# A change to a kernel

A Trainium2 kernel in Tile. Each change is traced through the code before it is run; then its result is given, and at the end why.

## The inputs

The reference program's inputs, by name, type and shape:

~~~text
x: float32 [512, 512]
src: int32 [16896]
dst: int32 [16896]
edge_type_2: int32 [16896]
L0_gnn_Wq: float32 [512, 512]
L0_gnn_bq: float32 [512]
L0_gnn_Wk: float32 [512, 512]
L0_gnn_bk: float32 [512]
L0_gnn_Wv: float32 [512, 512]
L0_gnn_bv: float32 [512]
L0_gnn_Wo: float32 [512, 512]
L0_gnn_bo: float32 [512]
L0_gnn_W1: float32 [512, 1024]
L0_gnn_b1: float32 [1024]
L0_gnn_W2: float32 [1024, 512]
L0_gnn_b2: float32 [512]
L0_gnn_g1: float32 [512]
L0_gnn_be1: float32 [512]
L0_gnn_g2: float32 [512]
L0_gnn_be2: float32 [512]
L1_gnn_lin_W: float32 [512, 512]
L1_gnn_lin_b: float32 [512]
L1_gnn_lin_a: float32 [512]
L1_gnn_conv_W1: float32 [2, 512, 512]
L1_gnn_conv_b1: float32 [2, 512]
L1_gnn_conv_a: float32 [2]
L1_gnn_conv_W2: float32 [2, 512, 512]
L1_gnn_conv_b2: float32 [2, 512]
L1_gnn_bn_gamma: float32 [2, 512]
L1_gnn_bn_beta: float32 [2, 512]
L2_gnn_W: float32 [512, 512]
L2_gnn_b: float32 [512]
L3_gnn_basis1: float32 [30, 512, 512]
L3_gnn_att1: float32 [2, 30]
L3_gnn_gate_w1: float32 [2, 512, 1]
L3_gnn_root1: float32 [512, 512]
L3_gnn_bias1: float32 [512]
L3_gnn_basis2: float32 [30, 512, 512]
L3_gnn_att2: float32 [2, 30]
L3_gnn_gate_w2: float32 [2, 512, 1]
L3_gnn_root2: float32 [512, 512]
L3_gnn_bias2: float32 [512]
~~~

## The kernel

This version passes the check below.

~~~python
from contextlib import ExitStack
import concourse.bass as bass
import concourse.tile as tile
from concourse import mybir
from concourse.masks import make_identity
from concourse._compat import with_exitstack
F32 = mybir.dt.float32
F16 = mybir.dt.float16
I32 = mybir.dt.int32
F32R = mybir.dt.float32r
AF = mybir.ActivationFunctionType
ALU = mybir.AluOpType
AX = mybir.AxisListType
P = 128
N = 512
D = 512
T = N // P
E = 16896
NCH = E // P
H = 8
HD = D // H
NB = 30
KB = NB * T
RB = 4
G = 16
FEW = 4095
LESS = 2.0 ** -12
MARGIN = 2
SIGNED = (14, 27, 27, 27)
AHEAD = 4
EPS = 1e-5
SLOPE = 0.01
HALF = 1984 * LESS
ROUND = 1.5 * 2.0 ** 23
BQ, BK, B1, CB1, CB2, GAM, BET, GW1, GW2, NCOL = 0, 4, 8, 16, 24, 32, 40, 48, 56, 64
CA, AT1, AT2, NSC = 0, 2, 62, 122
ROWS = ["bv", "bo", "g1", "be1", "b2", "g2", "be2", "lin_b", "lin_a", "l2_b", "bias1", "bias2"]
class Stream:
    def __init__(self, loads, ahead):
        self.loads, self.tiles, self.at, self.ahead = loads, [], 0, ahead
        self.start(ahead)
    def start(self, upto):
        while len(self.tiles) < min(upto, len(self.loads)):
            self.tiles.append(self.loads[len(self.tiles)]())
    def take(self):
        self.at += 1
        self.start(self.at + self.ahead - 1)
        return self.tiles[self.at - 1]
@with_exitstack
def gnn_kernel(ctx: ExitStack, tc: tile.TileContext, out: bass.AP, a: dict):
    nc = tc.nc
    const = ctx.enter_context(tc.tile_pool(name="const", bufs=1))
    small = ctx.enter_context(tc.tile_pool(name="small", bufs=2))
    work = ctx.enter_context(tc.tile_pool(name="work", bufs=1))
    wpool = ctx.enter_context(tc.tile_pool(name="w", bufs=3))
    rpool = ctx.enter_context(tc.tile_pool(name="rows", bufs=5))
    spool = ctx.enter_context(tc.tile_pool(name="sums", bufs=2))
    bpool = ctx.enter_context(tc.tile_pool(name="basis", bufs=AHEAD))
    pbas = ctx.enter_context(tc.tile_pool(name="pbas", bufs=1, space=bass.MemoryType.PSUM))
    edges = ExitStack()
    psum = [edges.enter_context(tc.tile_pool(name="psum", bufs=1, space=bass.MemoryType.PSUM))]
    turn = [["ao", "ao", "ps"], 0]
    def bank(tag):
        return psum[-1].tile([P, 512], F32, tag=tag, name=tag, bufs={"cnt": 2, "ao": 2, "ps": 1, "acc": 4, "pr": 2, "pg": 1}[tag])
    def ps():
        turn[1] += 1
        return bank(turn[0][turn[1] % len(turn[0])])
    def big(tag):
        return work.tile([P, T, 512], F32, tag=tag, name="big" + tag)
    def nat(ap):
        return ap.rearrange("(k p) f -> p k f", p=P)
    ep = edges.enter_context(tc.tile_pool(name="edges", bufs=1))
    op = edges.enter_context(tc.tile_pool(name="onehot", bufs=6))
    raw = ExitStack()
    rp = raw.enter_context(tc.tile_pool(name="raw", bufs=1))
    idx = rp.tile([P, 3, P], I32, name="idx")
    idx2 = rp.tile([NCH - P, 3, P], I32, name="idx2")
    for i, name in enumerate(("dst", "src", "edge_type_2")):
        nc.sync.dma_start(idx[:, i, :], a[name][0:P * P].rearrange("(c p) -> c p", p=P))
        nc.sync.dma_start(idx2[:, i, :], a[name][P * P:E].rearrange("(c p) -> c p", p=P))
    x = const.tile([P, T, D], F32, name="x")
    nc.scalar.dma_start(x, nat(a["x"]))
    cols = const.tile([P, NCOL], F32, name="cols")
    nc.gpsimd.dma_start(cols, a["cols"])
    scal = const.tile([P, NSC], F32, name="scal")
    nc.gpsimd.dma_start(scal, a["scal"].to_broadcast([P, NSC]))
    ident = const.tile([P, P], F32, name="ident")
    make_identity(nc, ident)
    it = rp.tile([P, N], I32, name="it")
    nc.gpsimd.iota(it, pattern=[[1, N]], base=0, channel_multiplier=0)
    Bc = [const.tile([P, T, N], F32, name=f"Bc{r}") for r in range(2)]
    zero = ep.tile([P, 512], F16, name="zero")
    nc.gpsimd.memset(zero, 0.0)
    def w_load(ap, queue=nc.gpsimd):
        def load():
            t = wpool.tile([P, T, 512], F32, tag="w", name="w")
            queue.dma_start(t, nat(ap))
            return t
        return load
    weights = Stream(
        [w_load(a[n], nc.sync) for n in ("Wq", "Wk", "Wv")] + [w_load(a["Wo"])]
        + [w_load(a["W1"][:, 512 * i:512 * i + 512]) for i in range(2)]
        + [w_load(a["W2"][512 * i:512 * i + 512, :]) for i in range(2)]
        + [w_load(a["lin_WT"])]
        + [w_load(a[n][l]) for l in range(2) for n in ("conv_W1T", "conv_W2T")]
        + [w_load(a[n]) for n in ("l2_W", "root1", "root2")],
        2,
    )
    def row_load(i):
        def load():
            t = rpool.tile([P, 512], F32, tag="row", name="row")
            nc.gpsimd.dma_start(t, a["rows"][i:i + 1, :].to_broadcast([P, 512]))
            return t
        return load
    rows = Stream([row_load(i) for i in range(len(ROWS))], 4)
    def basis_load(l, n, g):
        def load():
            t = bpool.tile([KB, RB, 512], F32, tag="basis", name="basis")
            of = a[f"basis{l + 1}"].rearrange("b (q n j g) o -> (b q) n j g o", q=T, j=4, g=RB)
            nc.sync.dma_start(t, of[:, n, :, g, :])
            return t
        return load
    bases = Stream([basis_load(l, n, g) for l in range(2) for n in range(P // G) for g in range(RB)], 0)
    bases.ahead = AHEAD
    dram = ctx.enter_context(tc.tile_pool(name="dram", bufs=1, space=bass.MemoryType.DRAM))
    summed = [dram.tile([P // G, P, 512], F32, name=f"summed{l}") for l in range(2)]
    wide = [const.tile([P, 64], F32, name=f"wide{l}") for l in range(2)]
    sums = []
    def basis_step(n=1):
        for _ in range(n):
            if bases.at == 2 * P // RB:
                return
            l, at = divmod(bases.at, P // RB)
            t = bases.take()
            n, g = divmod(at, RB)
            if g == 0:
                sums[:] = [pbas.tile([P, 512], F32, tag="bas", name="bas")]
            for j in range(4):
                tc.keep_in_program_order(nc.tensor.matmul(
                    sums[0][32 * j:32 * j + 32, :], lhsT=wide[l][:KB, 24 - 8 * g:56 - 8 * g],
                    rhs=t[:, j, :], start=(g == 0), stop=(g == RB - 1)))
            if g == RB - 1:
                o = spool.tile([P, 512], F32, tag="sums", name="sums")
                nc.scalar.copy(o, sums[0])
                nc.scalar.dma_start(summed[l][n], o)
    def wrel_load(l, r):
        def load():
            t = late.tile([P, T, 512], F32, tag="wrel", name="wrel", bufs=2)
            of = summed[l].rearrange("n (x m) o -> (n x) m o", m=2 * T)
            nc.gpsimd.dma_start(t, of[:, T * r:T * r + T, :])
            return t
        return load
    eps = const.tile([P, 1], F32, name="eps")
    nc.vector.memset(eps, EPS)
    ones = const.tile([P, 1], F32, name="ones")
    nc.vector.memset(ones, 1.0)
    def select():
        vi = rp.tile([P, NB], I32, name="vi")
        nc.gpsimd.iota(vi, pattern=[[-T, NB]], base=0, channel_multiplier=1)
        qi = rp.tile([P, T], I32, name="qi")
        nc.gpsimd.iota(qi, pattern=[[1, T]], base=0, channel_multiplier=0)
        v = rp.tile([P, NB], F32, name="v")
        nc.vector.tensor_copy(v, vi)
        q4 = rp.tile([P, T], F32, name="q4")
        nc.vector.tensor_copy(q4, qi)
        low = rp.tile([P, NB], F32, name="low")
        nc.vector.tensor_scalar(low, v, 0.0, None, op0=ALU.is_ge)
        sel = rp.tile([P, NB], F32, name="sel")
        nc.vector.scalar_tensor_tensor(sel, v, float(T - 1), low, op0=ALU.is_le, op1=ALU.mult)
        pick = rp.tile([P, 5, NB], F32, name="pick")
        nc.vector.tensor_mul(pick[:, 0, :], v, sel)
        att = scal[:, AT1:AT1 + 4 * NB].rearrange("p (x b) -> p x b", b=NB)
        nc.vector.tensor_mul(pick[:, 1:5, :], att, sel[:, None, :].to_broadcast([P, 4, NB]))
        got = rp.tile([P, 5], F32, name="got")
        nc.vector.tensor_reduce(got, pick, AX.X, ALU.add)
        isq = rp.tile([P, T], F32, name="isq")
        nc.vector.tensor_scalar(isq, q4, got[:, 0:1], None, op0=ALU.is_equal)
        for l in range(2):
            nc.gpsimd.memset(wide[l], 0.0)
            for r in range(2):
                at = 1 + 2 * l + r
                nc.vector.tensor_scalar(wide[l][:, 24 + T * r:24 + T * r + T], isq, got[:, at:at + 1], None,
                                        op0=ALU.mult)
    def product(p, pairs):
        for i, (lhsT, rhs) in enumerate(pairs):
            nc.tensor.matmul(p, lhsT=lhsT, rhs=rhs, start=(i == 0), stop=(i == len(pairs) - 1))
    def ts(i):
        return slice(i * P, (i + 1) * P)
    def flip(src, s, dst=None):
        p = ps()
        for k in range(T):
            nc.tensor.transpose(p[:, ts(k)], src[:, s, ts(k)], ident)
        p = p.rearrange("q (k n) -> q k n", k=T)
        if dst is None:
            return p
        nc.scalar.copy(dst[:, :, ts(s)], p)
    def stat(name, n=1):
        return small.tile([P, n], F32, name=name, bufs=3)
    def stats(v):
        st = stat("st", 6)
        nc.vector.bn_stats(st, v)
        mv = stat("mv", 2)
        nc.vector.bn_aggr(mv, st)
        sd = stat("sd")
        nc.scalar.activation(sd, mv[:, 1:2], AF.Sqrt, bias=eps)
        rstd = stat("rstd")
        nc.vector.reciprocal(rstd, sd)
        return mv[:, 0:1], rstd
    def norm_relu(to, v):
        mean, rstd = stats(v)
        nm = stat("nm")
        nc.vector.tensor_scalar(nm, mean, rstd, -1.0, op0=ALU.mult, op1=ALU.mult)
        nc.scalar.activation(to, v, AF.Relu, bias=nm, scale=rstd)
    def norm_affine(v, g, b):
        mean, rstd = stats(v)
        nc.vector.scalar_tensor_tensor(v, v, mean, g, op0=ALU.subtract, op1=ALU.mult)
        nc.vector.scalar_tensor_tensor(v, v, rstd, b, op0=ALU.mult, op1=ALU.add)
    Cl = const.tile([P, T, N], F32, name="Cl")
    mask = const.tile([P, T, N], F16, name="mask")
    deg = const.tile([P, T], F32, name="deg")
    share = NCH // T
    span = [(max(0, share * t - MARGIN), min(NCH, share * t + share + MARGIN)) for t in range(T)]
    tiles_of = [[t for t in range(T) if span[t][0] <= c < span[t][1]] for c in range(NCH)]
    iot = ep.tile([P, N], F16, name="iot")
    nc.vector.tensor_copy(iot, it)
    key = ep.tile([P, 4, NCH], F32, name="key")
    p = ps()
    pk = p[:, :3 * NCH].rearrange("p (i c) -> p i c", i=3)
    for ix, c0 in ((idx, 0), (idx2, P)):
        n = ix.shape[0]
        kn = rp.tile([n, 3, P], F32, name=f"kn{c0}")
        nc.vector.tensor_copy(kn, ix)
        for i in range(3):
            nc.tensor.transpose(pk[:, i, c0:c0 + n], kn[:, i, :], ident[:n, :n])
    nc.vector.tensor_copy(key[:, 0:2, :], pk[:, 0:2, :])
    nc.vector.tensor_scalar(key[:, 2, :], pk[:, 2, :], 0.0, LESS, op0=ALU.is_equal, op1=ALU.max)
    nc.vector.tensor_scalar(key[:, 3, :], key[:, 1, :], -1.0, 0.5, op0=ALU.mult, op1=ALU.add)
    made = {}
    made["h"], made["hT"] = big("A"), big("B")
    for t in range(T):
        norm_relu(made["h"][:, t, :], x[:, t, :])
    for t in range(T):
        flip(made["h"], t, made["hT"])
    lim = rp.tile([P, 2, NCH], F32, name="lim")
    for c0 in range(NCH):
        if c0 and tiles_of[c0] == tiles_of[c0 - 1]:
            continue
        c1 = next((c for c in range(c0, NCH) if tiles_of[c] != tiles_of[c0]), NCH)
        nc.gpsimd.memset(lim[:, 0, c0:c1], float(P * tiles_of[c0][0]))
        nc.gpsimd.memset(lim[:, 1, c0:c1], float(P * tiles_of[c0][-1] + P))
    stray = ep.tile([P, NCH], F32, name="stray")
    flag = const.tile([1, 1], I32, name="flag")
    few = const.tile([1, 1], I32, name="few")
    def look_for_strays():
        over = rp.tile([P, NCH], F32, name="over")
        nc.vector.tensor_tensor(stray, key[:, 0, :], lim[:, 0, :], ALU.is_lt)
        nc.vector.tensor_tensor(over, key[:, 0, :], lim[:, 1, :], ALU.is_ge)
        nc.vector.tensor_add(stray, stray, over)
        some = rp.tile([P, 1], F32, name="some")
        nc.vector.tensor_reduce(some, stray, AX.X, ALU.max)
        p = ps()
        nc.tensor.matmul(p[0:1, 0:1], lhsT=some, rhs=ones, start=True, stop=True)
        nc.vector.tensor_copy(flag, p[0:1, 0:1])
    nc.gpsimd.memset(mask, 0.0)
    strayed = dram.tile([2, P, T * N], F32, name="strayed")
    def count_strays():
        far = ep.tile([P, 3, NCH], F32, name="far")
        for r in range(2):
            nc.vector.scalar_tensor_tensor(far[:, r, :], key[:, 0, :], 1.0, stray, op0=ALU.add, op1=ALU.mult)
            kind = small.tile([P, N], F32, name="u")
            nc.vector.tensor_scalar(kind[:, :NCH], key[:, 2, :], 1.0, None, op0=(ALU.is_equal, ALU.not_equal)[r])
            nc.vector.tensor_mul(far[:, r, :], far[:, r, :], kind[:, :NCH])
            nc.vector.memset(Bc[r], 0.0)
        nc.vector.tensor_scalar(far[:, 2, :], key[:, 1, :], 1.0, None, op0=ALU.add)
        nc.vector.tensor_scalar(far, far, -1.0, None, op0=ALU.add)
        with tc.For_i(0, NCH, 1):
            hs = op.tile([P, N], F16, name="hs")
            nc.vector.tensor_scalar(hs, iot, far[:, 2, 0:1], None, op0=ALU.is_equal)
            for t in range(T):
                for r in range(2):
                    hd = op.tile([P, 2 * P], F16, name="hd")
                    nc.vector.tensor_scalar(hd[:, :P], iot[:, ts(t)], far[:, r, 0:1], None, op0=ALU.is_equal)
                    p = bank("ps")
                    nc.tensor.matmul(p, lhsT=hd[:, :P], rhs=hs, start=True, stop=True)
                    nc.vector.tensor_add(Bc[r][:, t, :], Bc[r][:, t, :], p)
            step = small.tile([P, N], F32, name="u")[:, :3 * (NCH - 1)].rearrange("p (i c) -> p i c", i=3)
            nc.vector.tensor_copy(step, far[:, :, 1:])
            nc.vector.tensor_copy(far[:, :, :NCH - 1], step)
        for t in range(T):
            some = small.tile([P, N], F32, name="u")
            nc.vector.tensor_add(some, Bc[0][:, t, :], Bc[1][:, t, :])
            nc.vector.tensor_scalar(mask[:, t, :], some, 0.0, None, op0=ALU.is_gt)
        for r in range(2):
            nc.gpsimd.dma_start(strayed[r], Bc[r].rearrange("p t n -> p (t n)"))
    def project_T(at, tag, name):
        w = weights.take()
        o = made[name] = big(tag)
        for m in range(T):
            p = ps()
            product(p, [(w[:, k, ts(m)], made["hT"][:, k, :]) for k in range(T)])
            nc.scalar.activation(o[:, m, :], p, AF.Identity, bias=cols[:, at + m:at + m + 1])
            yield
    def project_v():
        w = weights.take()
        v = made["v"] = big("E")
        bv = rows.take()
        for t in range(T):
            p = ps()
            product(p, [(made["hT"][:, k, ts(t)], w[:, k, :]) for k in range(T)])
            nc.vector.tensor_add(v[:, t, :], p, bv)
            yield
    signed = [{c0 + i for i in range(c1 - c0) if (i + 1) * SIGNED[t] // (c1 - c0) > i * SIGNED[t] // (c1 - c0)}
              for t, (c0, c1) in enumerate(span)]
    bank_of = {}
    for t in range(T):
        for c in range(*span[t]):
            bank_of.setdefault(c, 0 if c in signed[t] else 1)
    in_bank = [[[c for c in range(*span[t]) if bank_of[c] == b] for b in range(2)] for t in range(T)]
    assert all(len(cs) <= 31 for pair in in_bank for cs in pair)
    kept = {}
    def chunk(c, t, cnt):
        b = bank_of[c]
        if c in kept:
            hd, hs, first = kept.pop(c)
        else:
            first = tiles_of[c][0]
            both = len(tiles_of[c]) == 2
            w = P * len(tiles_of[c])
            hd = op.tile([P, 2 * P], F16, name="hd", tag="hd2" if both else "hd", bufs=4 if both else 6)
            nc.vector.tensor_scalar(hd[:, :w], iot[:, P * first:P * first + w], key[:, 0, c:c + 1],
                                    key[:, 2, c:c + 1], op0=ALU.is_equal, op1=ALU.mult)
            hs = op.tile([P, N], F16, name="hs", tag="hs2" if both else "hs", bufs=4 if both else 6)
            if b == 0:
                nc.scalar.activation(hs, iot, AF.Sign, bias=key[:, 3, c:c + 1])
            else:
                nc.vector.tensor_scalar(hs, iot, key[:, 1, c:c + 1], None, op0=ALU.is_equal)
            if both:
                kept[c] = hd, hs, first
        nc.tensor.matmul(cnt[b], lhsT=hd[:, ts(t - first)], rhs=hs,
                         start=(c == in_bank[t][b][0]), stop=(c == in_bank[t][b][-1]))
    def counted(t, cnt):
        left = ep.tile([P, N + 1], F32, name="left")
        nc.scalar.copy(left[:, 1:], cnt[0])
        nc.scalar.activation(left[:, 0:1], cnt[0][:, N - 1:N], AF.Copy, scale=-1.0)
        nc.scalar.copy(Bc[1][:, t, :], cnt[1])
        nc.vector.tensor_sub(Bc[0][:, t, :], cnt[0], left[:, :N])
        nc.vector.scalar_tensor_tensor(mask[:, t, :], cnt[1], 0.0, mask[:, t, :], op0=ALU.is_gt, op1=ALU.max)
        nc.vector.scalar_tensor_tensor(mask[:, t, :], Bc[0][:, t, :], 0.0, mask[:, t, :], op0=ALU.is_gt, op1=ALU.max)
    def typed(t, rest):
        for b in range(2):
            v, u = Bc[b][:, t, :], rest[b][:, t, :]
            tc.keep_in_program_order(
                nc.vector.tensor_scalar(u, v, (0.5, 1.0)[b], -HALF, op0=ALU.mult, op1=ALU.add))
            nc.vector.tensor_scalar(v, u, ROUND, -ROUND, op0=ALU.add, op1=ALU.add)
            nc.vector.tensor_sub(u, u, v)
        nc.vector.tensor_add(rest[0][:, t, :], rest[0][:, t, :], rest[1][:, t, :])
        nc.vector.tensor_add(Bc[0][:, t, :], Bc[0][:, t, :], Bc[1][:, t, :])
        nc.vector.tensor_scalar(Bc[1][:, t, :], rest[0][:, t, :], 1 / LESS, 2 * HALF / LESS, op0=ALU.mult, op1=ALU.add)
    def transposed(t):
        total = small.tile([P, N], F32, name="u")
        nc.vector.tensor_add(total, Bc[0][:, t, :], Bc[1][:, t, :])
        loops = small.tile([P, N], F32, name="z")
        nc.scalar.activation(loops, total, AF.Copy, accum_out=deg[:, t:t + 1])
        p = ps()
        for s in range(T):
            nc.tensor.transpose(p[:, ts(s)], total[:, ts(s)], ident)
        nc.scalar.copy(Cl[:, :, ts(t)], p.rearrange("p (s n) -> p s n", s=T))
        nc.vector.tensor_add(Cl[:, t, ts(t)], Cl[:, t, ts(t)], ident)
    NH = N // 2
    ao = {}
    pool = []
    def heads():
        for q in range(2):
            for b in range(2):
                for i in range(2):
                    yield 4 * q + 2 * b + i, 2 * q + i, b
    def tree(sc, to, op_):
        half = pool[0].tile([P, H // 2, NH], F32, name="half", bufs=1)
        nc.vector.tensor_tensor(half, sc[:, 0:4, :], sc[:, 4:8, :], op_)
        nc.vector.tensor_tensor(half[:, 0:2, :], half[:, 0:2, :], half[:, 2:4, :], op_)
        nc.vector.tensor_tensor(to, half[:, 0, :], half[:, 1, :], op_)
    def attention(part, mt):
        ns = slice(part * NH, (part + 1) * NH)
        qT, kT = made["q"], made["k"]
        sc = pool[0].tile([P, H, NH], F32, name="sc")
        for q in range(2):
            p = psum[0].tile([P, 2, 2, NH], F32, tag="sc", name="psc", bufs=1)
            for i in range(2):
                for b in range(2):
                    bs = slice(HD * b, HD * b + HD)
                    nc.tensor.matmul(p[:, b, i, :], lhsT=kT[bs, 2 * q + i, ts(mt)], rhs=qT[bs, 2 * q + i, ns],
                                     start=True, stop=True)
            nc.vector.scalar_tensor_tensor(
                sc[:, 4 * q:4 * q + 4, :], p.rearrange("p b i n -> p (b i) n"), HD ** -0.5,
                mask[:, mt, None, ns].to_broadcast([P, 4, NH]), op0=ALU.mult, op1=ALU.mult)
            yield
        mx = pool[0].tile([P, NH], F32, name="mx")
        tree(sc, mx, ALU.max)
        yield
        nc.vector.tensor_sub(sc, sc, mx[:, None, :].to_broadcast([P, H, NH]))
        nc.scalar.activation(sc, sc, AF.Exp)
        yield
        rec = pool[0].tile([P, NH], F32, name="rec")
        tree(sc, rec, ALU.add)
        nc.vector.reciprocal(rec, rec)
        yield
        nc.vector.tensor_mul(sc, sc, rec[:, None, :].to_broadcast([P, H, NH]))
        yield
        if mt == 0:
            ao[part] = [bank(("ao", "cnt")[part]) for _ in range(2)]
            for j in range(2):
                nc.tensor.matmul(ao[part][j], lhsT=zero[:, :P], rhs=zero, start=True, stop=False)
        for s, hp, b in heads():
            nc.tensor.matmul(
                ao[part][hp // 2][HD * b:HD * b + HD, hp % 2 * NH:hp % 2 * NH + NH],
                lhsT=made["v"][:, mt, (2 * hp + b) * HD:(2 * hp + b + 1) * HD], rhs=sc[:, s, :],
                start=False, stop=False)
        if mt == T - 1:
            for j in range(2):
                nc.tensor.matmul(ao[part][j], lhsT=zero[:, :P], rhs=zero, start=False, stop=True)
                nc.scalar.copy(aoT[:, 2 * j:2 * j + 2, ns], ao[part][j].rearrange("p (i n) -> p i n", i=2))
        yield
    def chain(*gens):
        for g in gens:
            yield from g
    def advance(gen, n=1):
        for _ in range(n):
            next(gen, None)
    proj = chain(project_T(BQ, "C", "q"), project_T(BK, "D", "k"))
    proj_v = project_v()
    for t in range(T):
        cnt = [bank("cnt") for _ in range(2)]
        side = attention(0, t - 1) if t else None
        n = 0
        if t == 1:
            advance(proj_v)
            advance(side)
        for c in range(*span[t]):
            chunk(c, t, cnt)
            n += 1
            if t == 0 and n == 4:
                look_for_strays()
                bases.start(AHEAD)
            if t == 0 and n == 12:
                select()
                raw.close()
                pool.append(edges.enter_context(tc.tile_pool(name="attn", bufs=2)))
            if t == 0 and n % 4 == 0:
                advance(proj)
            if t == 1 and n % 8 == 0:
                advance(proj_v)
            if t and n % 5 == 3:
                advance(side)
            if n % 7 == 3 and (t or n > 20):
                basis_step()
        if t == 0:
            strays = nc.values_load(flag[0:1, 0:1])
            with tc.If(strays > 0):
                count_strays()
        if t:
            for _ in side:
                pass
        counted(t, cnt)
        if t == 0:
            for _ in proj:
                pass
        if t == 1:
            for _ in proj_v:
                pass
            aoT = big("B")
    last = None
    for part, mt in ((0, 3), (1, 0), (1, 1), (1, 2), (1, 3)):
        g = attention(part, mt)
        advance(g, 2)
        if last:
            advance(last, 2)
            basis_step(mt % 2)
            advance(last, 2)
            basis_step(2)
            for _ in last:
                pass
        else:
            basis_step(2)
        advance(g, 1)
        last = g
    basis_step(2)
    for _ in last:
        pass
    edges.close()
    psum.append(ctx.enter_context(tc.tile_pool(name="psum2", bufs=1, space=bass.MemoryType.PSUM)))
    turn[0] = ["pr", "pr", "pg"]
    late = ctx.enter_context(tc.tile_pool(name="late", bufs=1))
    h = made["h"]
    def rounded(counts, tag):
        r = late.tile([P, T, N], F32R, tag=tag, name=tag)
        for t in range(T):
            nc.gpsimd.tensor_copy(r[:, t, :], counts[:, t, :])
        return counts, r
    def parts(hi, lo):
        return [late.tile([P, T, 512], F32R, tag=t, name=t) if t in "FG" else
                work.tile([P, T, 512], F32R, tag=t, name="big" + t) for t in (hi, lo)]
    def f32(v):
        return v.bitcast(F32)
    def exactly(emit):
        with tc.If(made["few"] > 0) as branch:
            emit(lambda v: v, 1)
        with branch.Else():
            emit(f32, 0)
    def settle(l, h2T, m, xn):
        if l == 0:
            p = flip(h2T, m)
            nc.scalar.copy(xn[0][:, :, ts(m)], p)
            nc.vector.tensor_sub(xn[1][:, :, ts(m)], p, f32(xn[0][:, :, ts(m)]))
        else:
            nc.vector.tensor_add(x[:, :, ts(m)], x[:, :, ts(m)], flip(h2T, m))
    w = weights.take()
    bo, g1, be1 = (rows.take() for _ in range(3))
    h1, h1T = big("C"), big("D")
    for t in range(T):
        p = ps()
        product(p, [(aoT[:, k, ts(t)], w[:, k, :]) for k in range(T)])
        v = h1[:, t, :]
        nc.vector.tensor_add(v, p, bo)
        nc.vector.tensor_add(v, v, h[:, t, :])
        norm_affine(v, g1, be1)
        if t:
            flip(h1, t - 1, h1T)
    basis_step(3)
    rest = [late.tile([P, T, N], F32, tag="wrel", name="rest", bufs=2) for _ in range(2)]
    for t in range(T):
        typed(t, rest)
    strays = nc.values_load(flag[0:1, 0:1], engines=[mybir.EngineType.Pool])
    with tc.If(strays > 0):
        for r in range(2):
            for t in range(T):
                some = late.tile([P, N], F32, name="some")
                nc.gpsimd.dma_start(some, strayed[r, :, t * N:(t + 1) * N])
                nc.gpsimd.tensor_add(Bc[r][:, t, :], Bc[r][:, t, :], some)
    w = [weights.take(), weights.take()]
    ff = [big("E"), big("B")]
    for half in range(2):
        ns = slice(half * NH, (half + 1) * NH)
        for i in range(2):
            for m in range(T):
                p = ps()
                product(p[:, :NH], [(w[i][:, k, ts(m)], h1T[:, k, ns]) for k in range(T)])
                at = B1 + T * i + m
                nc.scalar.activation(ff[i][:, m, ns], p[:, :NH], AF.Relu, bias=cols[:, at:at + 1])
                if half == 0 and i == 0 and m == 2:
                    flip(h1, T - 1, h1T)
            basis_step(2)
    w = [weights.take(), weights.take()]
    b2, g2, be2 = (rows.take() for _ in range(3))
    y, hT = big("A"), big("D")
    for t in range(T):
        p = ps()
        product(p, [(ff[i][:, k, ts(t)], w[i][:, k, :]) for i in range(2) for k in range(T)])
        v = y[:, t, :]
        nc.vector.tensor_add(v, p, b2)
        nc.vector.tensor_add(v, v, h1[:, t, :])
        norm_affine(v, g2, be2)
        nc.vector.tensor_add(x[:, t, :], x[:, t, :], v)
        norm_relu(v, x[:, t, :])
        if t > 1:
            flip(y, t - 2, hT)
        transposed(t)
        if t:
            basis_step(1)
    high = small.tile([P, T], F32, name="high", bufs=1)
    nc.vector.tensor_scalar(high, deg, float(FEW - 1), None, op0=ALU.is_gt)
    p = ps()
    nc.tensor.matmul(p[0:1, 0:T], lhsT=ones, rhs=high, start=True, stop=True)
    sum4 = small.tile([P, 1], F32, name="sum4", bufs=1)
    nc.vector.tensor_reduce(sum4[0:1, :], p[0:1, 0:T], AX.X, ALU.add)
    nc.vector.tensor_scalar(few, sum4[0:1, :], 0.0, None, op0=ALU.is_equal)
    sd = stat("sd4", T)
    nc.scalar.activation(sd, deg, AF.Sqrt, bias=ones)
    dinv = const.tile([P, T], F32, name="dinv")
    nc.vector.reciprocal(dinv, sd)
    made["few"] = nc.values_load(few[0:1, 0:1], engines=[mybir.EngineType.PE])
    Clx = rounded(Cl, "R0")
    w = weights.take()
    lin_b, lin_a = rows.take(), rows.take()
    xn = parts("C", "F")
    acc = [bank("acc") for _ in range(T)]
    def gather(ks):
        def emit(f, c):
            for k in ks:
                for m in range(T):
                    for i in range(2):
                        nc.tensor.matmul(acc[m], lhsT=f(xn[i][:, k, ts(m)]), rhs=Clx[c][:, k, :],
                                         start=(k == 0 and i == 0), stop=(k == T - 1 and i == 1))
        exactly(emit)
    for t in range(T):
        if t == 3:
            flip(y, 3, hT)
            gather((0,))
        p = ps()
        product(p, [(hT[:, k, ts(t)], w[:, k, :]) for k in range(T)])
        if t == 0:
            flip(y, 2, hT)
        z = small.tile([P, 512], F32, name="z")
        nc.vector.tensor_add(z, p, lin_b)
        u = small.tile([P, 512], F32, name="u")
        nc.vector.scalar_tensor_tensor(u, z, 0.0, lin_a, op0=ALU.min, op1=ALU.mult)
        nc.vector.scalar_tensor_tensor(u, z, 0.0, u, op0=ALU.max, op1=ALU.add)
        nc.scalar.copy(xn[0][:, t, :], u)
        nc.vector.tensor_sub(xn[1][:, t, :], u, f32(xn[0][:, t, :]))
    gather((1, 2, 3))
    for l in range(2):
        aT = big("E")
        if l:
            acc = [bank("acc") for _ in range(T)]
            def emit(f, c):
                for m in range(T):
                    product(acc[m], [(f(xn[i][:, k, ts(m)]), Clx[c][:, k, :]) for k in range(T) for i in range(2)])
            exactly(emit)
        for m in range(T):
            p = acc[m]
            if m % 2:
                nc.vector.tensor_copy(aT[:, m, :], p)
            else:
                nc.scalar.copy(aT[:, m, :], p)
        w = weights.take()
        h1T = big("B")
        for m in range(T):
            p = ps()
            product(p, [(w[:, k, ts(m)], aT[:, k, :]) for k in range(T)])
            at = CB1 + T * l + m
            z = small.tile([P, 512], F32, name="z")
            nc.scalar.activation(z, p, AF.Identity, bias=cols[:, at:at + 1])
            u = small.tile([P, 512], F32, name="u")
            nc.vector.tensor_scalar(u, z, 0.0, scal[:, CA + l:CA + l + 1], op0=ALU.min, op1=ALU.mult)
            nc.vector.scalar_tensor_tensor(h1T[:, m, :], z, 0.0, u, op0=ALU.max, op1=ALU.add)
        basis_step(2)
        w = weights.take()
        h2T = big("D")
        if l == 0:
            xn = parts("A", "G")
        for m in range(T):
            p = ps()
            product(p, [(w[:, k, ts(m)], h1T[:, k, :]) for k in range(T)])
            at = CB2 + T * l + m
            v = h2T[:, m, :]
            nc.scalar.activation(v, p, AF.Identity, bias=cols[:, at:at + 1])
            mean, rstd = stats(v)
            at = T * l + m
            sg = stat("sg")
            nc.vector.tensor_mul(sg, rstd, cols[:, GAM + at:GAM + at + 1])
            off = stat("off")
            nc.vector.tensor_mul(off, mean, sg)
            nc.vector.tensor_sub(off, cols[:, BET + at:BET + at + 1], off)
            nc.scalar.activation(v, v, AF.Relu, bias=off, scale=sg)
            if m > 1:
                settle(l, h2T, m - 2, xn)
        if l == 0:
            settle(l, h2T, 2, xn)
            basis_step(2)
            settle(l, h2T, 3, xn)
        else:
            basis_step(2)
            settle(l, h2T, 2, xn)
            basis_step(3)
            settle(l, h2T, 3, xn)
            basis_step(4)
    h, hT = big("A"), big("B")
    w = weights.take()
    hs = parts("C", "F")
    for t in range(T):
        norm_relu(h[:, t, :], x[:, t, :])
    for t in range(T):
        flip(h, t, hT)
        p = ps()
        product(p, [(hT[:, k, ts(t)], w[:, k, :]) for k in range(T)])
        nc.scalar.activation(hs[0][:, t, :], p, AF.Copy, scale=dinv[:, t:t + 1])
        nc.vector.scalar_tensor_tensor(hs[1][:, t, :], p, dinv[:, t:t + 1], f32(hs[0][:, t, :]),
                                       op0=ALU.mult, op1=ALU.subtract)
    l2_b, bias = rows.take(), rows.take()
    h = big("D")
    for t in range(T):
        p = ps()
        def emit(f, c):
            product(p, [(Clx[c][:, k, ts(t)], f(hs[i][:, k, :])) for k in range(T) for i in range(2)])
        exactly(emit)
        z = small.tile([P, 512], F32, name="z")
        nc.vector.scalar_tensor_tensor(z, p, dinv[:, t:t + 1], l2_b, op0=ALU.mult, op1=ALU.add)
        u = small.tile([P, 512], F32, name="u")
        nc.vector.scalar_tensor_tensor(u, z, SLOPE, z, op0=ALU.mult, op1=ALU.max)
        nc.vector.tensor_add(x[:, t, :], x[:, t, :], u)
        norm_relu(h[:, t, :], x[:, t, :])
    class Layer:
        def __init__(self, l, h, hT):
            self.h, self.hT, self.root = h, hT, weights.take()
            self.gw = cols[:, (GW1, GW2)[l]:(GW1, GW2)[l] + 8]
            self.gates = bank("pg")
            self.out = []
        def look(self, t):
            flip(self.h, t, self.hT)
            product(self.gates[:, 2 * t:2 * t + 2],
                    [(self.hT[:, k, ts(t)], self.gw[:, 2 * k:2 * k + 2]) for k in range(T)])
        def begin(self, t):
            self.out.append(bank("acc"))
            for k in range(T):
                nc.tensor.matmul(self.out[t], lhsT=self.hT[:, k, ts(t)], rhs=self.root[:, k, :],
                                 start=(k == 0), stop=False)
        def messages(self, tg, tu):
            gate = small.tile([P, T, 2], F32, name="gate")
            nc.scalar.activation(gate.rearrange("p t r -> p (t r)"), self.gates[:, :2 * T], AF.Sigmoid)
            g = [parts(*tags) for tags in tg]
            for r in range(2):
                for t in range(T):
                    v, by = self.h[:, t, :], gate[:, t, r:r + 1]
                    nc.scalar.activation(g[r][0][:, t, :], v, AF.Copy, scale=by)
                    nc.vector.scalar_tensor_tensor(g[r][1][:, t, :], v, by, f32(g[r][0][:, t, :]),
                                                   op0=ALU.mult, op1=ALU.subtract)
            self.uT = []
            turn[0] = ["pr", "pr", "pg"]
            for r in range(2):
                o = big(tu[r])
                for m in range(T):
                    p = ps()
                    def emit(f, c):
                        product(p, [(f(g[r][i][:, k, ts(m)]), Bcx[r][c][:, k, :])
                                    for k in range(T) for i in range(2)])
                    exactly(emit)
                    if m % 2:
                        nc.vector.tensor_copy(o[:, m, :], p)
                    else:
                        nc.scalar.copy(o[:, m, :], p)
                self.uT.append(o)
            turn[0] = ["pr"]
        def end(self, t, wrel):
            for r in range(2):
                for k in range(T):
                    nc.tensor.matmul(self.out[t], lhsT=self.uT[r][:, k, ts(t)], rhs=wrel[r][:, k, :],
                                     start=False, stop=(r == 1 and k == T - 1))
            return self.out[t]
    Bcx = [rounded(Bc[0], "R0"), rounded(Bc[1], "R1")]
    turn[0] = ["pr"]
    first = Layer(0, h, big("E"))
    first.look(0)
    first.look(1)
    first.begin(0)
    first.look(2)
    basis_step(1)
    first.look(3)
    for t in range(1, T):
        first.begin(t)
    first.messages(("AB", "GF"), "CD")
    basis_step(2 * P // RB)
    bias2 = rows.take()
    for t in range(T):
        nc.vector.tensor_add(x[:, t, :], x[:, t, :], bias2)
    wrel = [wrel_load(0, r)() for r in range(2)]
    second = Layer(1, big("A"), big("B"))
    for t in range(T):
        p = first.end(t, wrel)
        v = second.h[:, t, :]
        nc.vector.tensor_add(v, p, bias)
        nc.scalar.activation(v, v, AF.Relu)
        if t:
            second.look(t - 1)
        if t > 1:
            second.begin(t - 2)
    second.look(3)
    for t in (2, 3):
        second.begin(t)
    wrel = [wrel_load(1, r)() for r in range(2)]
    second.messages(("EF", "GD"), "CE")
    for t in range(T):
        p = second.end(t, wrel)
        o = small.tile([P, 512], F32, name="u")
        nc.vector.tensor_add(o, p, x[:, t, :])
        nc.sync.dma_start(out[ts(t), :], o)
_WHOLE = {"Wq": "L0_gnn_Wq", "Wk": "L0_gnn_Wk", "Wv": "L0_gnn_Wv", "Wo": "L0_gnn_Wo", "W1": "L0_gnn_W1",
          "W2": "L0_gnn_W2", "l2_W": "L2_gnn_W", "basis1": "L3_gnn_basis1", "basis2": "L3_gnn_basis2",
          "root1": "L3_gnn_root1", "root2": "L3_gnn_root2", "x": "x", "src": "src", "dst": "dst",
          "edge_type_2": "edge_type_2"}
_ROWS = {"bv": "L0_gnn_bv", "bo": "L0_gnn_bo", "g1": "L0_gnn_g1", "be1": "L0_gnn_be1", "b2": "L0_gnn_b2",
         "g2": "L0_gnn_g2", "be2": "L0_gnn_be2", "lin_b": "L1_gnn_lin_b", "lin_a": "L1_gnn_lin_a",
         "l2_b": "L2_gnn_b", "bias1": "L3_gnn_bias1", "bias2": "L3_gnn_bias2"}
_COLS = ["L0_gnn_bq", "L0_gnn_bk", "L0_gnn_b1", "L1_gnn_conv_b1", "L1_gnn_conv_b2", "L1_gnn_bn_gamma",
         "L1_gnn_bn_beta"]
def kernel(**inputs):
    import numpy as np
    import concourse.bacc as bacc
    from concourse.bass_utils import run_bass_kernel_spmd
    i = {k: np.asarray(v) for k, v in inputs.items()}
    laid = {k: i[v] for k, v in _WHOLE.items()}
    laid["lin_WT"] = i["L1_gnn_lin_W"].T
    laid["conv_W1T"] = i["L1_gnn_conv_W1"].transpose(0, 2, 1)
    laid["conv_W2T"] = i["L1_gnn_conv_W2"].transpose(0, 2, 1)
    laid["rows"] = np.stack([i[_ROWS[n]] for n in ROWS])
    over_p = [i[n].reshape(-1, P).T for n in _COLS]
    over_p += [i[f"L3_gnn_gate_w{l}"].reshape(2, T, P).transpose(2, 1, 0).reshape(P, 2 * T) for l in (1, 2)]
    laid["cols"] = np.concatenate(over_p, axis=1)
    laid["scal"] = np.concatenate(
        [i[n].reshape(-1) for n in ("L1_gnn_conv_a", "L3_gnn_att1", "L3_gnn_att2")])[None, :]
    nc = bacc.Bacc("TRN2", target_bir_lowering=False, num_devices=1)
    arrays, args = {}, {}
    for name, v in laid.items():
        v = np.ascontiguousarray(v)
        arrays[f"in_{name}"] = v
        args[name] = nc.dram_tensor(f"in_{name}", v.shape, mybir.dt.from_np(v.dtype), kind="ExternalInput").ap()
    res = nc.dram_tensor("res", (N, D), F32, kind="ExternalOutput").ap()
    with tile.TileContext(nc) as tc:
        gnn_kernel(tc, res, args)
    r = run_bass_kernel_spmd(nc, [arrays], core_ids=[0])
    return r.results[0]["res"]
~~~

## The check

Each version is built for the chip and then run in the instruction-level simulator with its race detector on. The run must end, and the outputs must be finite and agree with the reference within bounds. A version can fail by a data race, a semaphore race, a deadlock, NaN or inf, wrong values, a read of memory that it has not written, or a refusal by the build. The simulator fills memory that was never written with NaN and refuses most reads of bytes that still belong to an earlier tile. Tile gives a tile its slot at its first write; tiles of one tag take their slots in the order in which the code first writes them, while other ready work may be reordered; a deadlock over slots is found when the kernel is built.

## Change 1, to the kernel above

~~~diff
--- before.py
+++ after.py
@@ -6,6 +6,7 @@
 from concourse._compat import with_exitstack
 F32 = mybir.dt.float32
 F16 = mybir.dt.float16
+BF16 = mybir.dt.bfloat16
 I32 = mybir.dt.int32
 F32R = mybir.dt.float32r
 AF = mybir.ActivationFunctionType
@@ -26,10 +27,11 @@
 FEW = 4095
 LESS = 2.0 ** -12
 MARGIN = 2
-SIGNED = (14, 27, 27, 27)
+SIGNED = (14, 24, 24, 24)
 AHEAD = 4
 EPS = 1e-5
 SLOPE = 0.01
+FAR = -1e30
 HALF = 1984 * LESS
 ROUND = 1.5 * 2.0 ** 23
 BQ, BK, B1, CB1, CB2, GAM, BET, GW1, GW2, NCOL = 0, 4, 8, 16, 24, 32, 40, 48, 56, 64
@@ -79,7 +81,8 @@
         nc.sync.dma_start(idx[:, i, :], a[name][0:P * P].rearrange("(c p) -> c p", p=P))
         nc.sync.dma_start(idx2[:, i, :], a[name][P * P:E].rearrange("(c p) -> c p", p=P))
     x = const.tile([P, T, D], F32, name="x")
-    nc.scalar.dma_start(x, nat(a["x"]))
+    for t in range(T):
+        nc.scalar.dma_start(x[:, t, :], a["x"][t * P:(t + 1) * P, :])
     cols = const.tile([P, NCOL], F32, name="cols")
     nc.gpsimd.dma_start(cols, a["cols"])
     scal = const.tile([P, NSC], F32, name="scal")
@@ -215,8 +218,9 @@
         mean, rstd = stats(v)
         nc.vector.scalar_tensor_tensor(v, v, mean, g, op0=ALU.subtract, op1=ALU.mult)
         nc.vector.scalar_tensor_tensor(v, v, rstd, b, op0=ALU.mult, op1=ALU.add)
-    Cl = const.tile([P, T, N], F32, name="Cl")
-    mask = const.tile([P, T, N], F16, name="mask")
+    apart = const.tile([P, T, N], BF16, name="apart")
+    far_off = const.tile([P, P], BF16, name="far_off")
+    nc.vector.tensor_scalar(far_off, ident, FAR, None, op0=ALU.mult)
     deg = const.tile([P, T], F32, name="deg")
     share = NCH // T
     span = [(max(0, share * t - MARGIN), min(NCH, share * t + share + MARGIN)) for t in range(T)]
@@ -261,7 +265,7 @@
         p = ps()
         nc.tensor.matmul(p[0:1, 0:1], lhsT=some, rhs=ones, start=True, stop=True)
         nc.vector.tensor_copy(flag, p[0:1, 0:1])
-    nc.gpsimd.memset(mask, 0.0)
+    nc.gpsimd.memset(apart, 1.0)
     strayed = dram.tile([2, P, T * N], F32, name="strayed")
     def count_strays():
         far = ep.tile([P, 3, NCH], F32, name="far")
@@ -289,7 +293,7 @@
         for t in range(T):
             some = small.tile([P, N], F32, name="u")
             nc.vector.tensor_add(some, Bc[0][:, t, :], Bc[1][:, t, :])
-            nc.vector.tensor_scalar(mask[:, t, :], some, 0.0, None, op0=ALU.is_gt)
+            nc.vector.tensor_scalar(apart[:, t, :], some, 0.0, None, op0=ALU.is_equal)
         for r in range(2):
             nc.gpsimd.dma_start(strayed[r], Bc[r].rearrange("p t n -> p (t n)"))
     def project_T(at, tag, name):
@@ -344,8 +348,8 @@
         nc.scalar.activation(left[:, 0:1], cnt[0][:, N - 1:N], AF.Copy, scale=-1.0)
         nc.scalar.copy(Bc[1][:, t, :], cnt[1])
         nc.vector.tensor_sub(Bc[0][:, t, :], cnt[0], left[:, :N])
-        nc.vector.scalar_tensor_tensor(mask[:, t, :], cnt[1], 0.0, mask[:, t, :], op0=ALU.is_gt, op1=ALU.max)
-        nc.vector.scalar_tensor_tensor(mask[:, t, :], Bc[0][:, t, :], 0.0, mask[:, t, :], op0=ALU.is_gt, op1=ALU.max)
+        for held in (cnt[1], Bc[0][:, t, :]):
+            nc.vector.scalar_tensor_tensor(apart[:, t, :], held, 0.0, apart[:, t, :], op0=ALU.is_equal, op1=ALU.mult)
     def typed(t, rest):
         for b in range(2):
             v, u = Bc[b][:, t, :], rest[b][:, t, :]
@@ -374,35 +378,34 @@
             for b in range(2):
                 for i in range(2):
                     yield 4 * q + 2 * b + i, 2 * q + i, b
-    def tree(sc, to, op_):
-        half = pool[0].tile([P, H // 2, NH], F32, name="half", bufs=1)
-        nc.vector.tensor_tensor(half, sc[:, 0:4, :], sc[:, 4:8, :], op_)
-        nc.vector.tensor_tensor(half[:, 0:2, :], half[:, 0:2, :], half[:, 2:4, :], op_)
-        nc.vector.tensor_tensor(to, half[:, 0, :], half[:, 1, :], op_)
     def attention(part, mt):
         ns = slice(part * NH, (part + 1) * NH)
         qT, kT = made["q"], made["k"]
         sc = pool[0].tile([P, H, NH], F32, name="sc")
         for q in range(2):
             p = psum[0].tile([P, 2, 2, NH], F32, tag="sc", name="psc", bufs=1)
+            for b in range(2):
+                nc.tensor.matmul(p[:, b], lhsT=far_off, rhs=apart[:, mt, None, ns].to_broadcast([P, 2, NH]),
+                                 start=True, stop=False)
             for i in range(2):
                 for b in range(2):
                     bs = slice(HD * b, HD * b + HD)
                     nc.tensor.matmul(p[:, b, i, :], lhsT=kT[bs, 2 * q + i, ts(mt)], rhs=qT[bs, 2 * q + i, ns],
-                                     start=True, stop=True)
-            nc.vector.scalar_tensor_tensor(
-                sc[:, 4 * q:4 * q + 4, :], p.rearrange("p b i n -> p (b i) n"), HD ** -0.5,
-                mask[:, mt, None, ns].to_broadcast([P, 4, NH]), op0=ALU.mult, op1=ALU.mult)
+                                     start=False, stop=(i == 1))
+            nc.scalar.copy(sc[:, 4 * q:4 * q + 4, :], p.rearrange("p b i n -> p (b i) n"))
             yield
-        mx = pool[0].tile([P, NH], F32, name="mx")
-        tree(sc, mx, ALU.max)
+        half = pool[0].tile([P, H // 2, NH], F32, name="half", bufs=1)
+        nc.vector.tensor_max(half, sc[:, 0:4, :], sc[:, 4:8, :])
+        nc.vector.tensor_max(half[:, 0:2, :], half[:, 0:2, :], half[:, 2:4, :])
+        nc.vector.tensor_max(half[:, 0, :], half[:, 0, :], half[:, 1, :])
         yield
-        nc.vector.tensor_sub(sc, sc, mx[:, None, :].to_broadcast([P, H, NH]))
-        nc.scalar.activation(sc, sc, AF.Exp)
+        nc.vector.tensor_sub(sc, sc, half[:, 0:1, :].to_broadcast([P, H, NH]))
+        nc.scalar.activation(sc, sc, AF.Exp, scale=HD ** -0.5)
         yield
-        rec = pool[0].tile([P, NH], F32, name="rec")
-        tree(sc, rec, ALU.add)
-        nc.vector.reciprocal(rec, rec)
+        p = bank("ps")[:, :NH]
+        product(p, [(ident, sc[:, j, :]) for j in range(H)])
+        rec = pool[0].tile([P, NH], F32, name="rec", bufs=2)
+        nc.vector.reciprocal(rec, p)
         yield
         nc.vector.tensor_mul(sc, sc, rec[:, None, :].to_broadcast([P, H, NH]))
         yield
@@ -441,10 +444,13 @@
             if t == 0 and n == 4:
                 look_for_strays()
                 bases.start(AHEAD)
+                strays = nc.values_load(flag[0:1, 0:1])
+                with tc.If(strays > 0):
+                    count_strays()
             if t == 0 and n == 12:
                 select()
                 raw.close()
-                pool.append(edges.enter_context(tc.tile_pool(name="attn", bufs=2)))
+                pool.append(edges.enter_context(tc.tile_pool(name="attn", bufs=3)))
             if t == 0 and n % 4 == 0:
                 advance(proj)
             if t == 1 and n % 8 == 0:
@@ -453,10 +459,6 @@
                 advance(side)
             if n % 7 == 3 and (t or n > 20):
                 basis_step()
-        if t == 0:
-            strays = nc.values_load(flag[0:1, 0:1])
-            with tc.If(strays > 0):
-                count_strays()
         if t:
             for _ in side:
                 pass
@@ -468,28 +470,24 @@
             for _ in proj_v:
                 pass
             aoT = big("B")
-    last = None
-    for part, mt in ((0, 3), (1, 0), (1, 1), (1, 2), (1, 3)):
-        g = attention(part, mt)
-        advance(g, 2)
-        if last:
-            advance(last, 2)
-            basis_step(mt % 2)
-            advance(last, 2)
-            basis_step(2)
-            for _ in last:
+    under = []
+    for block in ((0, 3), (1, 0), (1, 1), (1, 2), (1, 3), None, None):
+        if len(under) == 2:
+            for _ in under.pop(0):
                 pass
-        else:
-            basis_step(2)
-        advance(g, 1)
-        last = g
-    basis_step(2)
-    for _ in last:
-        pass
+            basis_step(1)
+        if under:
+            advance(under[-1], 2)
+            basis_step(1)
+        if block:
+            under.append(attention(*block))
+            advance(under[-1], 2)
+            basis_step(1)
     edges.close()
     psum.append(ctx.enter_context(tc.tile_pool(name="psum2", bufs=1, space=bass.MemoryType.PSUM)))
     turn[0] = ["pr", "pr", "pg"]
     late = ctx.enter_context(tc.tile_pool(name="late", bufs=1))
+    Cl = late.tile([P, T, N], F32, name="Cl")
     h = made["h"]
     def rounded(counts, tag):
         r = late.tile([P, T, N], F32R, tag=tag, name=tag)
~~~

### Trace

1. The hunks, in diff order.
 - A `BF16` name is added; `SIGNED` becomes (14, 24, 24, 24); `FAR = -1e30`.
 - `x` is loaded by four DMAs on the scalar queue, one per `x[:, t, :]`.
 - `Cl` leaves `const`; `mask` (F16) becomes `apart` (BF16, [P, T, N]); `far_off` [P, P] BF16 is new.
 - `apart` is memset to 1.0, and `count_strays` and `counted` write it with `is_equal`.
 - `attention`: a `far_off` matmul opens each of the two `sc` banks; ScalarE evacuates; `half` replaces `mx`; the sum over heads moves to TensorE in bank `ps`.
 - The strays branch moves to n == 4 of t == 0; the `attn` pool gets bufs=3.
 - The closing attention loop is rewritten with the list `under`; `Cl` is allocated in `late`.

2. `SIGNED`. The spans are 0..35, 31..68, 64..101 and 97..132. For t = 1, 37 chunks split into about 24 signed and 13 direct; for t = 0, 14 and 21. The assert `len(cs) <= 31` holds with room, and HALF = 1984·LESS rests on 31 chunks at most, so it still fits.

3. `x` in pieces. `nat` puts row k·128+p at [p, k]; the slice `a["x"][t * P:(t + 1) * P, :]` into `x[:, t, :]` is the same placement. All four are written before `norm_relu(made["h"][:, t, :], x[:, t, :])`.

4. The meaning of `apart`. Can a held count be non-zero yet wrongly pass `is_equal`? The counts are non-negative multiples of 2^-12 with magnitude at most 31·128, which fits fp32 exactly, so `Bc[0]` is exactly 0 where no signed edge exists. The product of the two tests is 1 only where neither bank holds an edge. The stray path writes the 0/1 start value in the same sense.

5. Is -1e30 equivalent to multiplying by 0? The softmax runs over the eight heads, since `half` folds `sc[:, 0:4]` against `sc[:, 4:8]`. Before, a masked pair had eight zeros and gave 1/8 each. Now all eight scores become the same rounded -1e30, since a score is far below its ulp; the difference to the maximum is 0, Exp gives 1, and the sum is 8. The values agree. `scale=HD ** -0.5` inside Exp replaces the earlier factor.

6. PSUM flags. `p[:, b]` is 2·256 fp32 = one bank. The `far_off` matmul has start=True over the whole bank, so every column's bit is set; the four score matmuls have start=False and add. Does a second start clear a bank in use? No: each bank has exactly one. The half i = 0 has no matmul with stop=True of its own; on hardware, by the Trainium skill's PSUM page, `last_mm` has no observable effect. Row tiles 0-63 and 64-127 keep separate banks (b = 0, b = 1), so the row-tile collision is avoided; the preceding 128-row matmul shares rows with both, and matmuls start and complete in program order by the TensorE page.

7. PSUM banks in the edges phase: cnt 2, ao 2, ps 1, sc 2, bas 1 = 8. The new `bank("ps")` in `attention` is written by `product` and read by `reciprocal` at once, so the single slot is released. `reciprocal` has one PSUM input, which is legal.

8. `half`, bufs=1. It is now read one stage later by `tensor_sub`. In the closing loop `advance(under[-1], 2)` emits the max and exp stages together, so one block's `half` ends before the next block's first write. No slot cycle.

9. The moved strays branch. `key`, `iot`, `lim` and `apart` are all written before the chunk loop, and `flag` by `look_for_strays` just above. The `raw` pool is still open at n == 4. `Bc` is overwritten only later by `counted`, an ordinary tracked dependency.

10. Space in bytes. Persistent pools: const 30912, small about 9088, work 40960, w 24576, rows 10240, sums 4096, basis 32768 = 152640. Edges: ep 8384, onehot 15360, attn 24576+4096+2048 = 30720, total 207104. Late: wrel 16384, some 2048, F and G 16384, R0 and R1 16384, Cl 8192 = 59392, total 212032, against about 212,800. It fits with about 800 bytes over. `Cl` is first written in `transposed`, called after `late` opens.

11. The closing loop by hand. `attention` yields seven times: q0, q1, max, exp, rec, mul, and last the `ao` stage. Call the blocks A = (0,3), B = (1,0), C = (1,1), D = (1,2), E = (1,3).
 - Trip 0: `under` empty; A appended, at yield 2.
 - Trip 1: length 1, no drain; A to 4; B appended, at 2.
 - Trip 2: length 2, A drained; B to 4; C at 2.
 - Trip 3: B drained; C to 4; D at 2.
 - Trip 4: C drained; D to 4; E at 2.
 - Trip 5 (None): length 2, D drained; `under` = [E]; E to 4; nothing appended.
 - Trip 6 (None): length is 1, so `if len(under) == 2` is false; E advances two, to 6.
 The loop ends, and `edges.close()` follows. Does anything drain E? The removed code ended with `for _ in last: pass`; the new code has no such line.

12. What E's missing seventh stage holds. It contains the last head matmuls of part 1, the closing zero matmul, and under `if mt == T - 1` the copy `nc.scalar.copy(aoT[:, 2 * j:2 * j + 2, ns], ...)` with ns = 256..512. That copy is the only writer of those columns of `aoT`; part 0's copy in block A covers 0..256 only. Then `product(p, [(aoT[:, k, ts(t)], w[:, k, :]) ...])` reads columns 256..384 at t = 2 and 384..512 at t = 3. `aoT = big("B")` takes the slot that `made["hT"]` filled, so those bytes still belong to the earlier tile.

13. Other effects: the open `ao[1]` banks are never copied, but this forms no cycle, as their matmuls read `made["v"]`, `sc` and `zero`, all written earlier. The basis steps lost in the loop are made up by `basis_step(2 * P // RB)`.

14. Weighing. The masking, PSUM and space changes close. The undrained E is certain on every schedule, with or without strays. The read of the upper half of `aoT` should be refused as bytes of an earlier tile, ahead of any NaN or a comparison of values; wrong values would need the stale data to be let through.

Verdict before the run: it reads memory that it has not written, or goes out of bounds (chance of passing: 3 in 100).

### Result

The version read memory that it had not written, or went out of bounds.

~~~text
RuntimeError: Attempt to read data for sbuf tensor bigB_923 (id: 244) accessed memory that's potentially conflicting with
  - bigB_163 (line 71, id: 34)
~~~

## Trying a fix

Steps 11 and 12 found this fault: `bigB_923` is `aoT`, whose columns 256..512 block (1, 3) never writes, and `bigB_163` is the earlier tile of that slot, `made["hT"]`. The trips on `None` must drain `under` even when it holds one generator.

~~~diff
--- before.py
+++ after.py
@@ -473,5 +473,5 @@
     under = []
     for block in ((0, 3), (1, 0), (1, 1), (1, 2), (1, 3), None, None):
-        if len(under) == 2:
+        if len(under) == 2 or (under and block is None):
             for _ in under.pop(0):
                 pass
~~~

Trip 5 still drains (1, 2) and takes (1, 3) to four yields; trip 6 now drains (1, 3), so both copies into columns 256..512 of `aoT` come before `edges.close()`. The number of basis steps in the loop is unchanged, and no tile is added. The remaining risk is a fault after this read that the first run never reached, such as wrong values from `apart` or the move of `Cl`; steps 4, 5 and 10 argue against those. Chance of passing: 88 in 100.

The patched version passed the check.

The run confirms that draining (1, 3) on trip 6 ends the refused read, and that no later fault shows in the check; the patched version was not run on a chip. The patch is a cure: it emits the missing stage, adds no order beyond that and gives up no part of the change. A drain of what remains in `under` just before `edges.close()` would do as well.

## Why change 1 failed

The rule comes from the statement of the check: a tile's bytes may not, for most reads, be read while they still belong to an earlier tile. In the original kernel the closing `for _ in last: pass` kept it, by driving the final block to its end. By the code a chip would be harmed too: the stale tile's values would enter rows 256 to 511 of `h1`, and from there the result (not run).

The trace in hindsight. Step 11 decided it, by running the last trips by hand, and step 12 by naming the missing copy and its reader. The message settles that the read was refused before any comparison of values, and the passing run of the patched version bears out the judgement that the masking, PSUM and space changes close.

Step 4 is false: "magnitude at most 31·128" does not hold for `Bc[0]`, a difference of sign sums that holds doubled counts, which the assert bounds by 2·31·128 = 7936; the factor 0.5 in `typed` confirms the doubling. Exactness still holds, since 7936 in steps of 2^-11 is 16252928 steps, below 2^24.

Step 10's sums recount to 207104 and 212032; the larger is about 800 bytes under the roughly 212,800 available.

Step 13 is false where it speaks of "the basis steps lost in the loop": the old closing loop with the `basis_step(2)` after it asks for 14 steps and the new loop for 15, so none is lost. The later `basis_step(2 * P // RB)` runs whatever remains in either version.

To carry over. When a closing loop over generators is rewritten as a sliding list, run its last trips by hand and check that every generator, the last one included, is driven to its final yield, where its only write to a shared tile may stand.
